# A change to a kernel

A Trainium2 kernel in raw Bass. Each change is traced through the code before it is run; then its result is given, and at the end why.

## The inputs

From the reference program:

~~~python
kernel_name = 'mk_conv_preact_d2_conv_nchw512_r4_0d3fc5'
~~~

The reference program's inputs, by name, type and shape:

~~~text
x: float32 [16, 128, 16, 16]
L0_conv_g_norm: float32 [128]
L0_conv_q_w1: float32 [128, 128]
L0_conv_q_dw: float32 [128, 1, 3, 3]
L0_conv_k_w1: float32 [128, 128]
L0_conv_k_dw: float32 [128, 1, 3, 3]
L0_conv_v_w1: float32 [128, 128]
L0_conv_v_dw: float32 [128, 1, 3, 3]
L0_conv_out_w: float32 [128, 128]
L0_conv_g_out: float32 [128]
L1_conv_w_qkv: float32 [384, 128]
L1_conv_w_dw: float32 [384, 1, 5, 5]
L1_conv_w_pw: float32 [384, 8, 1, 1]
L1_conv_w_proj: float32 [128, 256]
L1_conv_bn_gamma: float32 [128]
L1_conv_bn_beta: float32 [128]
L1_conv_bn_mean: float32 [128]
L1_conv_bn_var: float32 [128]
~~~

## The kernel

This version passes the check below. Parts that the changes do not touch are left out, as marked.

~~~python
from contextlib import ExitStack
import concourse.bass as bass
from concourse import mybir
F32 = mybir.dt.float32
F32R = mybir.dt.float32r
I32 = mybir.dt.int32
ALU = mybir.AluOpType
ACT = mybir.ActivationFunctionType
AX = mybir.AxisListType
P = 128
C = 128
B, HH, WW = 16, 16, 16
NPOS = HH * WW
PAIRS = B // 2
PC = 2 * NPOS
XL, XH = 4, 4
CG = 8
NG = 3 * C // CG
GT = C // CG
NQ = 4
QC = C // NQ
NS = NG // 2
TS = GT // 2
HC = C // 2
UC = NS * CG
US = 256
CHUNK = 8
NC = NS // CHUNK
XQ = 4
QN = B * HH // XQ
GR = (0, 0), (0, 1), (1, 0), (1, 1)
VARIANT = 1, 0, 0, 2
HD0 = 16
HD1 = 8
NH1 = C // HD1
K0, K1 = 3, 5
PITCH = 8
PAD = 16
# ... lines 39 to 42 left out
ROW_QUAD = 0, 1, 3, 2
GN1 = ((0, 2, 8), (2, 5, 10), (5, 8, 13))
KV_AT = 320
TSLOTS = 4
EPS = 1e-5
ATT_EPS = 1e-15
RSQRT_MAGIC = 1595932665.0
N0, N1 = -0.703952253, 0.703952253 * 2.38924456
H0, H1, H2 = 0.375, -1.25, 1.875
def conv_blocks_kernel(nc, x, g_norm, q_w1, q_dw, k_w1, k_dw, v_w1, v_dw, out_w, g_out,
                       w_qkv, w_dw, w_pw, w_proj, bn_gamma, bn_beta, bn_mean, bn_var, out):
    ctx = ExitStack()
    with ctx:
        def sb(name, shape, dt=F32):
            return ctx.enter_context(nc.sbuf_tensor(name, shape, dt))
        def sem(name):
            return ctx.enter_context(nc.semaphore(name))
# ... lines 60 to 68 left out
        zrow0 = cpos0[0:CG, 0:n0]
        zrow1 = xres[0:CG].rearrange("p i n -> p (i n)")[:, 0:n1]
        dwst1 = cpos0[0:CG, n0:n0 + NG * K1 * K1]
        dwst0 = cpos0[0:CG, n0 + NG * K1 * K1:n0 + NG * (K1 * K1 + K0 * K0)]
# ... lines 73 to 77 left out
        wpt = sb("wpt", [P, 2, C])
        w1q = sb("w1q", [P, C])
        pw = sb("pw", [P, NS, CG])
        ident = sb("ident", [P, P])
        mean4 = sb("mean4", [P, P])
# ... lines 83 to 87 left out
        vecs = sb("vecs", [P, 6])
        bn_inv = sb("bn_inv", [P, 1])
        bn_bias = sb("bn_bias", [P, 1])
        gstats = sb("gstats", [P, B, 6])
        gmv = sb("gmv", [P, B, 2])
        gtmp = sb("gtmp", [P, 3, B])
        newt = sb("newt", [P, 3, B])
        gn_s = sb("gn_s", [P, B])
# ... lines 96 to 110 left out
        staging = rings[:, 3:5].rearrange("p r s n -> p (r s n)")
        wst = [staging[:, n * C:(n + 1) * C] for n in range(10)]
        wproj = staging[:, 7 * C:9 * C]
        pwrep = staging[:, 10 * C:13 * C].rearrange("p (t x c) -> p t x c", t=3, x=WW)
        pwst = staging[:, 13 * C:13 * C + 3 * CG].rearrange("p (t c) -> p t c", t=3)
        with nc.sbuf_tensor("cin", [P, NC, XH, XQ, CHUNK, QN], F32) as cin:
# ... lines 117 to 120 left out
        sb("rest_of_cin", [P, NS * XH * B * HH - 2 * PAIRS * XL * C - 2 * PC])
        cpos = [t[:, :].rearrange("p (i x c) -> p i x c", i=PAIRS, x=XL) for t in (cpos0, cpos1, cpos2)]
        banks = ctx.enter_context(nc.psum_tensor("bank", [P, 8, 512], F32))
        bank = [banks[:, n, :] for n in range(8)]
        gn_sums = bank[0], bank[4], bank[7]
        s_x = [sem(f"x_quarter{n}_loaded") for n in range(4)]
# ... lines 127 to 133 stand in the diff
        s_r1 = sem("tap_rows1_in_dram")
        s_t0 = sem("taps0_shifted")
        s_t1 = sem("taps1_shifted")
        s_pool = sem("pool_chain")
        s_ident = sem("identity_ready")
        s_const = sem("block_masks_ready")
        s_mask = sem("small_masks_ready")
        s_bnw = sem("bn_folded")
        s_wt = sem("weights_transposed")
        s_wte = sem("weights_out_of_psum")
# ... lines 144 to 149 stand in the diff
        s_xg0 = sem("a_first_xg_second_image_ready")
        s_xgt = sem("a_xg_transposed")
# ... lines 152 to 156 left out
        s_qkv = sem("qkv_unit_done")
        s_cin = sem("conv_in_unit_ready")
# ... lines 159 to 164 stand in the diff
        s_qm = sem("a_q_max_ready")
        s_qs = sem("a_q_shifted")
# ... lines 167 to 185 left out
        s_q1 = sem("b_q_ready")
# ... lines 187 to 204 left out
        def tile(t, xl):
            return t[:, xl * P:(xl + 1) * P]
# ... lines 207 to 216 left out
        def quad(n):
            return slice(QC * n, QC * (n + 1))
# ... lines 219 to 222 left out
        def half(n):
            return slice(HC * n, HC * (n + 1))
# ... lines 225 to 237 left out
        def odd_quads(queue, g, r, to, q, done):
            frm = to - 1 if r == 0 else (to + 1) % XH
            queue.dma_start(cin[quad(2 * g + r), :, to, q], cin[quad(2 * g + 1 - r), :, frm, q]).then_inc(done, 16)
# ... lines 241 to 251 stand in the diff
            sp.dma_start(rows1, zrow1).then_inc(s_r1, 16)
            def spread(rows, ks, done):
                size = NS * ks * PITCH
                for g in range(2):
                    for r in range(2):
                        for l in range(XL):
                            o = PAD + g * size + ks // 2 - 2 - l + 4 * (1 - r)
                            at = QC * (2 * g + r) + CG * l
                            sp.dma_start(taps[at:at + CG, 0:size], rows[:, o:o + size]).then_inc(done, 16)
            def odd_quads_of_block(b):
                for q in range(XQ - 1):
                    sp.wait_ge(s_cin, 2 * PAIRS * b + 4 * (q + 1))
                    for to in (1, 3):
# ... lines 265 to 271 stand in the diff
                        both_odd_quads(sp, g, r, c)
            sp.wait_ge(s_r0, 16)
            spread(rows0, K0, s_t0)
            odd_quads_of_block(0)
            sp.wait_ge(s_r1, 16)
            sp.wait_ge(s_tn, NS)
            spread(rows1, K1, s_t1)
            odd_quads_of_block(1)
            for i in range(PAIRS):
                for b in range(2):
                    sp.wait_ge(s_y, 2 * i + b + 1)
                    sp.dma_start(out[2 * i + b].rearrange("c h w -> c (h w)"),
                                 ring_b[:, i % 2, b * NPOS:(b + 1) * NPOS]).then_inc(s_out[i % 2], 16)
            for n in range(2):
                sp.wait_ge(s_out[n], 16 * PAIRS)
        @block.gpsimd
        def _(pool):
            g = nc.gpsimd
            links = [0]
            def link(ins):
                links[0] += 1
                ins.then_inc(s_pool, 1)
                pool.wait_ge(s_pool, links[0])
            g.memset(mean4[:, :], 1.0 / 4)
            link(g.memset(ident[:, :], 0.0))
            g.affine_select(out=ident[:, :], in_=ident[:, :], compare_op=ALU.not_equal, fill=1.0,
                            base=0, pattern=[[-1, P]], channel_multiplier=1).then_inc(s_ident, 1)
            def block_diagonal(m, w):
                mw = m[:, :].rearrange("p (n w) -> p n w", w=w)
                link(g.affine_select(out=mw, in_=mw, compare_op=ALU.is_ge, fill=0.0, base=0,
                                     pattern=[[-w, P // w], [0, w]], channel_multiplier=1))
# ... lines 303 to 314 stand in the diff
                pool.wait_ge(s_lmv, n + 1)
                if n >= 1:
                    pool.wait_ge(s_ln, n)
                link(g.tensor_scalar(y.bitcast(I32), w.bitcast(I32), -0.5, RSQRT_MAGIC, ALU.mult, ALU.add))
                link(g.tensor_tensor(out=t, in0=y, in1=y, op=ALU.mult))
# ... lines 320 to 330 left out
                g.tensor_tensor(out=ln_b[:, n % 2, :], in0=less, in1=scale, op=ALU.mult).then_inc(s_ln, 1)
            for i in range(PAIRS):
                layernorm(i)
            def band(n, ks, weight):
                if n >= TSLOTS:
                    pool.wait_ge(s_grp, n - TSLOTS + 1)
                src = taps[:, 0:NS * ks * PITCH].rearrange("p (s k n) -> p s k n", s=NS, k=ks)[:, n % NS]
                dst = tband[:, n % TSLOTS, 0:ks * 3 * QC].rearrange("p (k v z) -> p k v z", k=ks, v=3)[:, :, 0]
                g.tensor_tensor(out=dst.rearrange("p k (x o) -> p k x o", o=CG),
                                in0=src[:, :, 0:XL].unsqueeze(3).broadcast_to([P, ks, XL, CG]),
                                in1=weight.unsqueeze(1).unsqueeze(1).broadcast_to([P, ks, XL, CG]),
                                op=ALU.mult).then_inc(s_tn, 1)
# ... lines 343 to 346 left out
            def q_shift(n):
                pool.wait_ge(s_qm, n + 1)
                g.tensor_tensor(out=heads_q(n), in0=heads_q(n), in1=over_heads(qmax, n),
                                op=ALU.subtract).then_inc(s_qs, 1)
            def q_scale(n):
                pool.wait_ge(s_qr, n + 1)
                g.tensor_tensor(out=heads_q(n), in0=heads_q(n), in1=over_heads(qsum, n),
                                op=ALU.mult).then_inc(s_qn, 1)
            pool.wait_ge(s_t0, 16 * WW)
# ... lines 356 to 378 left out
            for i in range(PAIRS):
# ... lines 380 to 382 left out
                if i == 2:
                    pool.wait_ge(s_t1, 16 * WW)
                    pool.wait_ge(s_wte, 2)
# ... lines 386 to 394 left out
        def _(act):
            a = nc.scalar
            for n, w in enumerate((q_w1, k_w1, v_w1, out_w)):
                act.dma_start(wst[n], w).then_inc(s_w0, 16)
            act.dma_start(vecs[:, 0:1], g_norm.rearrange("(c a) -> c a", a=1)).then_inc(s_w0, 16)
            for t, w in enumerate((q_dw, k_dw, v_dw)):
                n = GT * K0 * K0
                act.dma_start(dwst0[:, t * n:(t + 1) * n].rearrange("c (g k) -> c g k", g=GT),
# ... lines 403 to 414 stand in the diff
            act.wait_ge(s_w0, 16 * 5)
            a.activation(w0t[:, :], bank[0][:, 0:3 * C], ACT.Copy, scale=vecs[:, 0:1])
            a.mul(owt[:, :], bank[0][:, 3 * C:4 * C], 0.5).then_inc(s_wte, 1)
            def normed(n, src, dst):
# ... lines 419 to 435 left out
            def xn(i):
# ... lines 437 to 439 left out
                a.copy(ring_c[:, i % 2, :], bank[2][:, :]).then_inc(s_xn, 1)
            act.wait_ge(s_gn, 1)
            xg(0)
            for step in range(PAIRS + 2):
                if step + 1 < PAIRS:
                    if step + 1 == PAIRS // 2:
                        act.wait_ge(s_gn, 2)
                    xg(step + 1)
                if 0 <= step - 2 < PAIRS:
# ... lines 449 to 456 stand in the diff
                act.wait_ge(s_tn, n + 1)
                dst = tband[:, n % TSLOTS, 0:ks * 3 * QC].rearrange("p (k v z) -> p k v z", k=ks, v=3)
                for e in range(2):
                    last = a.activation(dst[:, :, 1 + e], dst[:, :, 0], ACT.Copy, scale=row_edge[:, e:e + 1])
                last.then_inc(s_tb, 1)
# ... lines 462 to 477 stand in the diff
                                  natural(xin[:, (2 * i + b) * NPOS:(2 * i + b + 1) * NPOS]))
                last.then_inc(s_xp, 1)
# ... lines 480 to 498 left out
            def q_out(i):
                if i >= 2:
                    act.wait_ge(s_o, i - 1)
                a.copy(ring_b[:, i % 2, :], bank[1][:, :]).then_inc(s_qc, 1)
            def k_out(i):
# ... lines 504 to 506 left out
                a.copy(ring_c[:, i % 2, :], bank[2][:, :]).then_inc(s_kp, 1)
            def tanh(i):
                act.wait_ge(s_o, i + 1)
                if i >= 2:
# ... lines 511 to 516 stand in the diff
            def xg1(i):
                act.wait_ge(s_gn, 3 + [i < i1 for i0, i1, _ in GN1].index(True))
# ... lines 519 to 526 left out
            def front1(i):
                act.wait_ge(s_cx, PAIRS) if i < 2 else act.wait_ge(s_kv, i - 1)
                act.wait_ge(s_o, PAIRS) if i < 2 else act.wait_ge(s_v1, i - 1)
                for n in range(2):
                    act.wait_ge(s_cin, 2 * (PAIRS + i) + n + 1)
                    at = slice(n * PC // 2, (n + 1) * PC // 2)
                    ps = unit(n)
                    a.activation(ring_c[:, i % 2, at].rearrange("p (l c) -> p l c", l=XL),
                                 ps[:, :, HC:2 * HC], ACT.Relu)
                    a.copy(ring_b[:, i % 2, at].rearrange("p (l c) -> p l c", l=XL),
                           ps[:, :, 2 * HC:3 * HC]).then_inc(s_vr, 1)
            def raw_q_out(i):
                act.wait_ge(s_qp, i + 1)
                act.wait_ge(s_pr, PAIRS) if i < 2 else act.wait_ge(s_num, i - 1)
                a.activation(ring_d[:, i % 2, :].rearrange("p (b n y) -> p b n y", b=2, y=HH),
                             bank[4][:, :].rearrange("p (n y b) -> p b n y", b=2, y=HH), ACT.Relu).then_inc(s_q1, 1)
            def q_out1(n):
                act.wait_ge(s_qt1, n + 1)
                act.wait_ge(s_num, PAIRS + n - 1)
                to = ring_d[:, n % 2, :].rearrange("p (b l h y) -> p b l h y", b=2, l=XL, h=XH)
                frm = bank[3][:, :].rearrange("p (l h y b) -> p b l h y", l=XL, h=XH, b=2)
# ... lines 548 to 551 left out
            def half_out(i):
                act.wait_ge(s_ot, i + 1)
                a.copy(half0[:, i, :], bank[7][:, :]).then_inc(s_half, 1)
            for step in range(FRONT1 + PAIRS + 4):
# ... lines 556 to 569 left out
                    half_out(n - 4)
                if 0 <= n < PAIRS:
# ... lines 572 to 578 stand in the diff
                    for k in range(2):
                        edges(NS + TSLOTS + k, K1)
            def k_relu(i):
                if i == 0:
                    act.wait_ge(s_ce, NS + 2 * TS)
# ... lines 584 to 595 left out
            def half1_out(i):
# ... lines 597 to 599 left out
                a.copy(half1[:, i % 2, :], bank[7][:, :]).then_inc(s_half, 1)
# ... lines 601 to 607 left out
        def _(dve):
            v = nc.vector
            links = [0]
            def link(ins, meanwhile=None):
                links[0] += 1
                n = links[0]
                ins.then_inc(s_chain, 1)
# ... lines 615 to 623 stand in the diff
                link(v.scalar_tensor_tensor(out=y, in0=t, scalar=N1 / N0, in1=y, op0=ALU.add, op1=ALU.mult), work)
                link(v.tensor_tensor(t, y, y, ALU.mult), work)
                link(v.scalar_tensor_tensor(out=t, in0=t, scalar=N0 * N0, in1=w, op0=ALU.mult, op1=ALU.mult), work)
# ... lines 627 to 648 stand in the diff
                                     op=ALU.add, axis=AX.XY))
                for e in range(2):
                    last = v.tensor_reduce(row_edge[:, e:e + 1],
                                           ident[:, :].rearrange("p (g m) -> p g m", g=2)[:, :, 48 * e:48 * e + 16],
                                           op=ALU.add, axis=AX.XY)
                link(last)
# ... lines 655 to 687 stand in the diff
                if xl == 0:
                    if n >= 1:
                        dve.wait_ge(s_lmv, n)
                    dve.wait_ge(s_xgt, n + 1) if n < PAIRS else dve.wait_ge(s_pr, n - PAIRS + 1)
                return v.bn_stats(lstats[:, xl, :], tile(src, xl))
            def moments(n, src, work, begun=0):
# ... lines 694 to 702 left out
                v.tensor_scalar(lnw[:, n % 2, 1, :], lmv[:, :, 0], -1.0, None, ALU.mult).then_inc(s_lmv, 1)
            def conv_in(n, i, ps):
                o = i % 2 * QN // 2
                v.transpose(cin[:, :, 2 * n, i // 2, :, o:o + QN // 2],
                            ps[:, :, 0:UC].rearrange("p l (s c) -> p s l c", c=CG)).then_inc(s_cin, 1)
            def x_stats(b0, b1):
                for b in range(b0, b1):
                    if b % 4 == 0:
# ... lines 711 to 724 stand in the diff
                    def convert(n, i=step - 3):
                        dve.wait_ge(s_qkv, 2 * i + n + 1)
                        conv_in(n, i, unit(2 + n))
                    work = [lambda n=n: convert(n) for n in range(2)]
                if step < PAIRS:
# ... lines 730 to 745 stand in the diff
                    g = 2 * (n % TS) + q
                    to, frm = cpos[n % NS // TS], bank[set_banks(n) + q]
                    if paired(n):
                        for x in range(2):
                            last = v.transpose(to[half(x), :, :, g * CG:(g + 1) * CG],
# ... lines 751 to 761 left out
            def k_max(i):
                dve.wait_ge(s_kq, i + 1)
                v.tensor_reduce(kneg[:, 2 * i:2 * i + 2],
                                bank[0][:, :].rearrange("p (n y b) -> p b n y", b=2, y=HH),
# ... lines 766 to 773 stand in the diff
                if m >= 0 and m % 2 == 0 and m // 2 < NQ:
# ... lines 775 to 788 left out
            def silu(i):
                dve.wait_ge(s_th, i + 1)
                v.scalar_tensor_tensor(out=ring_d[:, i % 2, :], in0=ring_d[:, i % 2, :], scalar=1.0,
                                       in1=bank[4][:, :], op0=ALU.add, op1=ALU.mult).then_inc(s_sl, 1)
            def x1(i):
                dve.wait_ge(s_zt, i + 1)
                dve.wait_ge(s_xp, i + 1)
                v.scalar_tensor_tensor(out=xres[:, i, :], in0=bank[7][:, :], scalar=vecs[:, 1:2],
                                       in1=xres[:, i, :], op0=ALU.mult, op1=ALU.add).then_inc(s_x1, 1)
# ... lines 798 to 805 left out
            def kv_mask(n):
# ... lines 807 to 812 left out
                v.tensor_tensor(ctxm[:, n % 2, :, C:C + NH1],
                                mask8[:, :].rearrange("p (h d) -> p h d", d=HD1)[:, :, 0].unsqueeze(1).broadcast_to([P, 2, NH1]),
                                kv[:, :, QC:QC + 1].broadcast_to([P, 2, NH1]), ALU.mult).then_inc(s_kvm, 1)
# ... lines 816 to 830 left out
            for step in range(FRONT1 + PAIRS + 1):
                work = []
                n = step - FRONT1
                if 0 <= step - 6 < PAIRS:
                    work.append(lambda: x1(step - 6))
                begun = 0
                for c, (i0, i1, at) in enumerate(GN1[:2]):
                    if step == at + 1 + (c == 0):
                        if 0 <= step - 4 < PAIRS:
# ... lines 840 to 846 stand in the diff
                    left()
                if 0 <= step - 3 < PAIRS:
# ... lines 849 to 854 stand in the diff
                    k_max(step)
                for c, (i0, i1, at) in enumerate(GN1[:2]):
                    if step == at:
                        gn_variance(2 + c, 2 * i0, 2 * (i1 - i0), gn_sums[c])
# ... lines 859 to 867 left out
                i0, i1, at = GN1[2]
# ... lines 869 to 877 stand in the diff
            dve.wait_ge(s_kv, PAIRS - 1)
            for b in range(2):
                last = v.tensor_scalar(ring_v[:, 0, b, :, 0:QC], blocks(cpos[2][:, 0].rearrange("p x c -> p (x c)")),
                                       mask_b[:, b:b + 1], None, ALU.mult)
            last.then_inc(s_vfirst, 1)
            def y(i):
# ... lines 884 to 886 left out
                for b in range(2):
                    v.tensor_tensor(natural(ring_b[:, i % 2, b * NPOS:(b + 1) * NPOS]),
                                    bank[2][:, b * NPOS:(b + 1) * NPOS].rearrange("p (l h y) -> p l h y", l=XL, h=XH),
                                    image3(xres[:, i, :], b), ALU.add).then_inc(s_y, 1)
# ... lines 891 to 899 left out
        def _(pe):
            t_ = nc.tensor
            def transposes(dst, src):
                for xl in range(XL):
                    last = t_.transpose(tile(dst, xl), src(xl), ident[:, :])
                return last
            def product(dst, stationary, moving, start=True, stop=True):
# ... lines 907 to 913 stand in the diff
                        for r in range(2):
                            x = (XL * (2 * n + r) - 2 + l) % WW
                            at = x % XL * P + x // XL * QC
                            o = l % 2 * US
                            last = product(bank[n0 + 2 * n + l // 2][quad(2 * g + r), o:o + UC], rows[:, at:at + QC],
# ... lines 919 to 923 left out
            pe.wait_ge(s_ident, 1)
# ... lines 925 to 927 left out
            last.then_inc(s_wt, 1)
            pe.wait_ge(s_wte, 1)
# ... lines 930 to 934 left out
            def front_units(i):
                pe.wait_ge(s_xn, i + 1)
                for n in range(2):
# ... lines 938 to 944 stand in the diff
                    i = step
# ... lines 946 to 959 left out
                if step == 2:
                    gn_mean(1, 1, B // 2, B // 2, bank[7])
            pe.wait_ge(s_nrm, PAIRS)
            pe.wait_ge(s_bnw, 1)
            pe.wait_ge(s_w, 16 * 8)
            pe.wait_ge(s_cin, 2 * PAIRS)
# ... lines 966 to 974 stand in the diff
                order = [ks // 2] + [k for k in range(ks) if k != ks // 2]
# ... lines 976 to 978 left out
                elif s >= 4:
# ... lines 980 to 987 stand in the diff
                    for j in (0, 2, 1, 3):
                        o = (3 * k + VARIANT[j]) * QC
                        for g in range(2):
                            at = quad(j if n < NS else ROW_QUAD[j])
                            dst = bank[set_banks(n) + g][at, 0:B * HH].rearrange("p (q i n) -> p q i n", q=XQ, i=2)
                            src = cin[half(g), s // CHUNK, j, :, s % CHUNK].rearrange("p q (i n) -> p q i n", i=2)
# ... lines 994 to 997 left out
            def conv_two_sets(m):
                order = [K1 // 2] + [k for k in range(K1) if k != K1 // 2]
# ... lines 1000 to 1002 left out
                if m == 0:
# ... lines 1004 to 1010 stand in the diff
                    for variant, x0, x1 in ((0, 1, 3), (1, 0, 1), (2, 3, 4)):
                        at = (3 * k + variant) * QC
                        for h in range(2):
                            s = 2 * m + h
                            for g in range(2):
                                o = B * HH * (variant == 2)
                                dst = bank[set_banks(NS + 2 * m) + g][quad(2 * h + (variant == 0)), o:o + (x1 - x0) * B * HH]
                                src = cin[half(g), c, x0:x1, :, s % CHUNK].rearrange("p x q (i n) -> p (x q) i n", i=2)
# ... lines 1019 to 1033 left out
            for n in range(NS):
                if n == 2:
                    pe.wait_ge(s_wte, 2)
# ... lines 1037 to 1055 left out
            def attend(i):
# ... lines 1057 to 1059 left out
                    pe.wait_ge(s_sl, i)
                for b in range(2):
# ... lines 1062 to 1067 stand in the diff
                for xl in range(XL):
                    last = product(tile(bank[5 + i % 2], xl), tile(ring_d[:, i % 2, :], xl), owt[:, :])
# ... lines 1070 to 1075 left out
            def qkv1(i):
# ... lines 1077 to 1082 left out
                for n in range(2):
                    if i >= 1:
# ... lines 1085 to 1091 stand in the diff
                    pe.wait_ge(s_ce, 2 * NS - 4)
                else:
                    pe.wait_ge(s_qc1, i)
                transposes(bank[3], lambda xl: cpos[0][:, i, xl]).then_inc(s_qt1, 1)
            def kv_product(n):
# ... lines 1097 to 1112 left out
                for x in range(2 * XL if n < PAIRS else XL):
                    for q in range(NQ):
                        if n < PAIRS:
                            rows, cols = half(q // 2), slice(x * HC + q % 2 * QC, x * HC + q % 2 * QC + QC)
# ... lines 1117 to 1119 left out
                        to = kv_sums(n).rearrange("p b c -> p (b c)")[quad(q)]
# ... lines 1121 to 1123 left out
            def attend1(n):
                pe.wait_ge(s_kvm, n + 1)
                pe.wait_ge(s_q1, n + 1) if n < PAIRS else pe.wait_ge(s_qc1, n - PAIRS + 1)
# ... lines 1127 to 1130 left out
                for b in range(2):
                    for j in range(2):
                        last = product(bank[5 + b][:, j * (C + NH1):(j + 1) * (C + NH1)],
                                       tile(ring_d[:, n % 2, :], 2 * b + j), ctxm[:, n % 2, b, :])
                last.then_inc(s_num, 1)
# ... lines 1136 to 1142 stand in the diff
            def gn_of_block1(c, k):
                i0, i1, _ = GN1[c]
                if k == 0:
                    pe.wait_ge((s_ke, s_sl, s_x1)[c], PAIRS)
                gn_mean(2 + c, k, 2 * i0, 2 * (i1 - i0), gn_sums[c])
            for step in range(FRONT1 + PAIRS + 2):
# ... lines 1149 to 1160 left out
                    context(step - 2)
                if 0 <= step - 1 < PAIRS:
# ... lines 1163 to 1168 stand in the diff
                    gn_of_block1(0, 1)
                if 0 <= n < PAIRS:
# ... lines 1171 to 1191 left out
            pe.wait_ge(s_q1, PAIRS)
# ... lines 1193 to 1241 left out
~~~

## The check

Each version is built for the chip and then run in the instruction-level simulator with its race detector on. The run must end, and the outputs must be finite and agree with the reference within bounds. A version can fail by a data race, a semaphore race, a deadlock, NaN or inf, wrong values, a read of memory that it has not written, or a refusal by the build. The simulator fills memory that was never written with NaN and refuses most reads of bytes that still belong to an earlier tile.

## Change 1, to the kernel above

~~~diff
--- before.py
+++ after.py
@@ -127,7 +127,6 @@
         s_w0 = sem("block0_weights_loaded")
         s_w = sem("other_weights_loaded")
         s_dw = sem("taps_loaded")
-        s_zero = sem("tap_rows_zeroed")
         s_z0 = sem("tap_rows0_ready")
         s_z1 = sem("tap_rows1_ready")
         s_r0 = sem("tap_rows0_in_dram")
@@ -144,6 +143,7 @@
         s_chain = sem("dve_chain")
         s_gnv = sem("gn_operand_ready")
         s_gnp = sem("gn_product_done")
+        s_gnr = sem("gn_sums_out_of_psum")
         s_gn = sem("gn_ready")
         s_xp = sem("residual_ready")
         s_xg = sem("a_xg_ready")
@@ -159,6 +159,7 @@
         s_tn = sem("inner_band_ready")
         s_tb = sem("band_ready")
         s_da = sem("odd_quads_of_first_quarters")
+        s_odd = sem("last_odd_quads_copied_by_engines")
         s_db = [sem(f"last_odd_quads_of_chunk{n}") for n in range(NC)]
         s_grp = sem("conv_sets_done")
         s_ce = sem("conv_banks_free")
@@ -241,11 +242,21 @@
         def both_odd_quads(queue, g, r, c):
             to, frm = (cin[quad(2 * g + n), c, :, XQ - 1] for n in (r, 1 - r))
             queue.dma_start(to[:, 1:4:2], frm[:, 2::-2] if r else frm[:, 0:3:2]).then_inc(s_db[c], 16)
+        def copied_odd_quads(i, to, g, r):
+            frm = to - 1 if r == 0 else (to + 1) % XH
+            o = i % 2 * QN // 2
+            return (cin[quad(2 * g + n), 0, t, XQ - 1, :, o:o + QN // 2] for n, t in ((r, to), (1 - r, frm)))
         @block.sync
         def _(sp):
             for n in range(4):
                 sp.dma_start(xin[:, n * 1024:(n + 1) * 1024].rearrange("p (b n) -> p b n", b=4),
                              x[4 * n:4 * n + 4].rearrange("b c h w -> c b (h w)")).then_inc(s_x[n], 16)
+            sp.dma_start(staging[:, 4 * C:7 * C].rearrange("p (t c) -> p t c", t=3),
+                          w_qkv.rearrange("(t p) c -> p t c", t=3)).then_inc(s_w, 16)
+            sp.dma_start(wproj, w_proj).then_inc(s_w, 16)
+            sp.dma_start(pwst, w_pw.rearrange("(t p) c h w -> p t (c h w)", t=3)).then_inc(s_w, 16)
+            for n, vec in enumerate((g_out, bn_gamma, bn_beta, bn_mean, bn_var)):
+                sp.dma_start(vecs[:, n + 1:n + 2], vec.rearrange("(c a) -> c a", a=1)).then_inc(s_w, 16)
             sp.wait_ge(s_z0, 1)
             sp.dma_start(rows0, zrow0).then_inc(s_r0, 16)
             sp.wait_ge(s_z1, 1)
@@ -265,7 +276,7 @@
                         for g, r in GR:
                             odd_quads(sp, g, r, to, q, s_da)
                 sp.wait_ge(s_cin, 2 * PAIRS * (b + 1))
-                for r in range(2):
+                for r in range(2 * b):
                     both_odd_quads(sp, 0, r, 0)
                 for c in range(1, NC):
                     for g, r in GR:
@@ -303,12 +314,27 @@
                 return g.affine_select(out=mw, in_=mw, compare_op=ALU.is_ge, fill=0.0, base=w - 1,
                                        pattern=[[w, P // w], [0, w]], channel_multiplier=-1)
             block_diagonal(mean4, 4).then_inc(s_const, 1)
-            g.memset(zrow0, 0.0).then_inc(s_zero, 1)
-            g.memset(zrow1, 0.0).then_inc(s_zero, 1)
+            g.memset(zrow0, 0.0)
+            link(g.memset(zrow1, 0.0))
             g.memset(mask16[:, :], float(HD0) ** -0.5)
             link(g.memset(mask8[:, :], 1.0))
             block_diagonal(mask16, HD0)
             block_diagonal(mask8, HD1).then_inc(s_const, 1)
+            def tap_rows():
+                pool.wait_ge(s_dw, 16 * 4)
+                rows = zrow0[:, PAD:PAD + NG * K0 * PITCH].rearrange("c (g s k n) -> c g s k n", g=2, s=NS, k=K0)
+                src = dwst0.rearrange("c (s g k n) -> c g s k n", s=NS, g=2, k=K0)
+                for h in range(2):
+                    last = g.tensor_copy(rows[:, h, :, :, 0:K0], src[:, h, :, :, ::-1])
+                last.then_inc(s_z0, 1)
+                rows = zrow1[:, PAD:PAD + NG * K1 * PITCH].rearrange("c (g t s k n) -> c g t s k n", g=2, t=3, s=TS,
+                                                                    k=K1)
+                src = dwst1.rearrange("c (s g t k n) -> c g t s k n", s=TS, g=2, t=3, k=K1)
+                for h in range(2):
+                    for t in range(3):
+                        last = g.tensor_copy(rows[:, h, t, :, :, 0:K1], src[:, h, t, :, :, ::-1])
+                last.then_inc(s_z1, 1)
+            tap_rows()
             def layernorm(n):
                 y, t = lnt[:, 0, :], lnt[:, 1, :]
                 scale, w, less = ln_s[:, n % 2, :], lnw[:, n % 2, 0, :], lnw[:, n % 2, 1, :]
@@ -403,12 +429,6 @@
                               w.rearrange("(g c) a h w -> c g (a h w)", c=CG)).then_inc(s_dw, 16)
             act.dma_start(dwst1.rearrange("c (g k) -> c g k", g=NG),
                           w_dw.rearrange("(g c) a h w -> c g (a h w)", c=CG)).then_inc(s_dw, 16)
-            act.dma_start(staging[:, 4 * C:7 * C].rearrange("p (t c) -> p t c", t=3),
-                          w_qkv.rearrange("(t p) c -> p t c", t=3)).then_inc(s_w, 16)
-            act.dma_start(wproj, w_proj).then_inc(s_w, 16)
-            act.dma_start(pwst, w_pw.rearrange("(t p) c h w -> p t (c h w)", t=3)).then_inc(s_w, 16)
-            for n, vec in enumerate((g_out, bn_gamma, bn_beta, bn_mean, bn_var)):
-                act.dma_start(vecs[:, n + 1:n + 2], vec.rearrange("(c a) -> c a", a=1)).then_inc(s_w, 16)
             act.wait_ge(s_ident, 1)
             a.activation(kneg[:, 0:1], ident[:, 0:1], ACT.Exp)
             act.wait_ge(s_wt, 1)
@@ -449,8 +469,8 @@
                     xn(step - 2)
                 if 0 <= step - 1 < PAIRS:
                     front_normed(step - 1)
-            def last_odd_quads(b):
-                act.wait_ge(s_cin, 2 * PAIRS * (b + 1))
+            def last_odd_quads_of_block1():
+                act.wait_ge(s_cin, 2 * PAIRS * 2)
                 for r in range(2):
                     both_odd_quads(act, 1, r, 0)
             def edges(n, ks):
@@ -462,16 +482,24 @@
             act.wait_ge(s_mask, 1)
             for n in range(TSLOTS):
                 edges(n, K0)
-            last_odd_quads(0)
+            act.wait_ge(s_cin, 2 * (PAIRS - 1))
+            for to in (1, 3):
+                for h, r in GR:
+                    to_quad, from_quad = copied_odd_quads(PAIRS - 2, to, h, r)
+                    a.copy(to_quad, from_quad).then_inc(s_odd, 1)
+            act.wait_ge(s_cin, 2 * PAIRS)
+            for r in range(2):
+                to_quad, from_quad = copied_odd_quads(PAIRS - 1, 3, 1, r)
+                a.copy(to_quad, from_quad).then_inc(s_odd, 1)
             act.wait_ge(s_wt, 2)
             a.copy(w1t[:, :].rearrange("p (t h e) -> p h t e", t=3, e=HD1),
                    bank[4][:, 0:3 * C].rearrange("p (h t e) -> p h t e", t=3, e=HD1))
             a.copy(w1q[:, :].rearrange("p (g s e) -> p g s e", g=2, e=HD1),
                    bank[4][:, 0:3 * C].rearrange("p (s g t e) -> p g s t e", g=2, t=3, e=HD1)[:, :, :, 0])
             for g in range(2):
-                a.copy(pw[half(g), :, :].rearrange("p (t s) o -> p t s o", t=3),
-                       bank[5][half(g), 0:3 * C].rearrange("p (s g t o) -> p g t s o", s=TS, g=2, t=3)[:, g])
-            a.copy(wpt[:, :, :].rearrange("p t c -> p (t c)"), bank[6][:, 0:2 * C]).then_inc(s_wte, 1)
+                last = a.copy(pw[half(g), :, :].rearrange("p (t s) o -> p t s o", t=3),
+                                  bank[5][half(g), 0:3 * C].rearrange("p (s g t o) -> p g t s o", s=TS, g=2, t=3)[:, g])
+            last.then_inc(s_wte, 1)
             def residual(i):
                 for b in range(2):
                     last = a.copy(image3(xres[:, i, :], b),
@@ -511,6 +539,8 @@
                     act.wait_ge(s_pr, i - 1)
                 a.activation(ring_d[:, i % 2, :], bank[4][:, :], ACT.Tanh, scale=0.5).then_inc(s_th, 1)
             def z_normed(i):
+                if i == 0:
+                    act.wait_ge(s_wt, 3)
                 if i >= 2:
                     act.wait_ge(s_zt, i - 1)
                 normed(PAIRS + i, bank[5 + i % 2][:, :], ring_e[:, i % 2, :])
@@ -572,7 +602,7 @@
                     front1(n)
                     raw_q_out(n)
                 if n == PAIRS - 1:
-                    last_odd_quads(1)
+                    last_odd_quads_of_block1()
                 if 0 <= n - 4 < TSLOTS:
                     edges(NS + n - 4, K1)
                 if n == PAIRS + 1:
@@ -615,9 +645,8 @@
                 if meanwhile:
                     meanwhile.pop(0)()
                 dve.wait_ge(s_chain, n)
-            def rsqrt(dst, var, n, work=None):
+            def rsqrt(dst, n, work=None):
                 w, y, t = newt[:, 0, 0:n], newt[:, 1, 0:n], newt[:, 2, 0:n]
-                link(v.tensor_scalar(w, var, EPS, None, ALU.add), work)
                 link(v.tensor_scalar(y.bitcast(I32), w.bitcast(I32), -0.5, RSQRT_MAGIC, ALU.mult, ALU.add), work)
                 link(v.tensor_tensor(t, y, y, ALU.mult), work)
                 link(v.tensor_tensor(t, t, w, ALU.mult), work)
@@ -627,22 +656,6 @@
                 link(v.tensor_scalar(w, t, N0 * H0, N0 * H1, ALU.mult, ALU.add), work)
                 link(v.tensor_tensor(t, t, w, ALU.mult), work)
                 link(v.scalar_tensor_tensor(out=dst, in0=t, scalar=N0 * H2, in1=y, op0=ALU.add, op1=ALU.mult), work)
-            def tap_rows():
-                dve.wait_ge(s_dw, 16 * 4)
-                dve.wait_ge(s_zero, 1)
-                rows = zrow0[:, PAD:PAD + NG * K0 * PITCH].rearrange("c (g s k n) -> c g s k n", g=2, s=NS, k=K0)
-                src = dwst0.rearrange("c (s g k n) -> c g s k n", s=NS, g=2, k=K0)
-                for g in range(2):
-                    last = v.tensor_copy(rows[:, g, :, :, 0:K0], src[:, g, :, :, ::-1])
-                last.then_inc(s_z0, 1)
-                dve.wait_ge(s_zero, 2)
-                rows = zrow1[:, PAD:PAD + NG * K1 * PITCH].rearrange("c (g t s k n) -> c g t s k n", g=2, t=3, s=TS,
-                                                                    k=K1)
-                src = dwst1.rearrange("c (s g t k n) -> c g t s k n", s=TS, g=2, t=3, k=K1)
-                for g in range(2):
-                    for t in range(3):
-                        last = v.tensor_copy(rows[:, g, t, :, :, 0:K1], src[:, g, t, :, :, ::-1])
-                last.then_inc(s_z1, 1)
             def small_masks():
                 v.tensor_reduce(mask_c[:, :], ident[:, :].rearrange("p (j o) -> p o j", o=CG), op=ALU.add, axis=AX.X)
                 link(v.tensor_reduce(mask_b[:, :], ident[:, :].rearrange("p (h y b) -> p b h y", h=XH, b=2),
@@ -655,33 +668,47 @@
                 for n in range(2):
                     v.tensor_copy(ring_v[:, n, :, :, QC], mask_b[:, :].unsqueeze(2).broadcast_to([P, 2, XL * NQ]))
                 v.tensor_scalar(row_edge[:, :], row_edge[:, :], -1.0, 1.0, ALU.mult, ALU.add).then_inc(s_mask, 1)
-            def fold_batchnorm():
+            def spread_pointwise():
                 dve.wait_ge(s_w, 16 * 8)
                 for t in range(3):
-                    v.tensor_copy(pwrep[:, t], pwst[:, t, :].unsqueeze(1).broadcast_to([P, WW, CG]))
-                rsqrt(bn_inv[:, :], vecs[:, 5:6], 1)
-                link(v.tensor_tensor(bn_bias[:, :], bn_inv[:, :], vecs[:, 2:3], ALU.mult))
-                v.tensor_scalar(wst[9].rearrange("p (g s e) -> p g s e", g=2, e=HD1),
-                                wst[7].rearrange("p (s g e) -> p g s e", g=2, e=HD1), bn_bias[:, :], None, ALU.mult)
-                v.tensor_scalar(wst[8], wst[8], bn_bias[:, :], None, ALU.mult).then_inc(s_bnw, 1)
-                link(v.tensor_tensor(bn_inv[:, :], bn_bias[:, :], vecs[:, 4:5], ALU.mult))
-                v.tensor_tensor(bn_bias[:, :], vecs[:, 3:4], bn_inv[:, :], ALU.subtract)
+                    last = v.tensor_copy(pwrep[:, t], pwst[:, t, :].unsqueeze(1).broadcast_to([P, WW, CG]))
+                last.then_inc(s_bnw, 1)
+            def fold_batchnorm():
+                w, y, t = (newt[:, n, 0:1] for n in range(3))
+                yield link(v.tensor_scalar(w, vecs[:, 5:6], EPS, None, ALU.add))
+                yield link(v.tensor_scalar(y.bitcast(I32), w.bitcast(I32), -0.5, RSQRT_MAGIC, ALU.mult, ALU.add))
+                yield link(v.tensor_tensor(t, y, y, ALU.mult))
+                yield link(v.tensor_tensor(t, t, w, ALU.mult))
+                yield link(v.scalar_tensor_tensor(out=y, in0=t, scalar=N1 / N0, in1=y, op0=ALU.add, op1=ALU.mult))
+                yield link(v.tensor_tensor(t, y, y, ALU.mult))
+                yield link(v.scalar_tensor_tensor(out=t, in0=t, scalar=N0 * N0, in1=w, op0=ALU.mult, op1=ALU.mult))
+                yield link(v.tensor_scalar(w, t, N0 * H0, N0 * H1, ALU.mult, ALU.add))
+                yield link(v.tensor_tensor(t, t, w, ALU.mult))
+                yield link(v.scalar_tensor_tensor(out=bn_inv[:, :], in0=t, scalar=N0 * H2, in1=y,
+                                                  op0=ALU.add, op1=ALU.mult))
+                yield link(v.tensor_tensor(bn_bias[:, :], bn_inv[:, :], vecs[:, 2:3], ALU.mult))
+                yield v.tensor_scalar(wst[9].rearrange("p (g s e) -> p g s e", g=2, e=HD1),
+                                      wst[7].rearrange("p (s g e) -> p g s e", g=2, e=HD1), bn_bias[:, :], None, ALU.mult)
+                yield v.tensor_scalar(wst[8], wst[8], bn_bias[:, :], None, ALU.mult).then_inc(s_bnw, 1)
+                yield link(v.tensor_tensor(bn_inv[:, :], bn_bias[:, :], vecs[:, 4:5], ALU.mult))
+                yield link(v.tensor_tensor(bn_bias[:, :], vecs[:, 3:4], bn_inv[:, :], ALU.subtract))
             def gn_aggregate(c, b0, n):
                 for b in range(b0, b0 + n):
                     last = v.bn_aggr(gmv[:, b, :], gstats[:, b, :])
                 last.then_inc(s_gnv, 1)
             def gn_variance(c, b0, n, ps):
-                m, d = gtmp[:, 0, 0:n], gtmp[:, 1, 0:n]
+                d = gtmp[:, 1, 0:n]
                 dve.wait_ge(s_gnp, 2 * c + 1)
                 dve.wait_ge(s_gnv, 2 * c + 1)
-                link(v.tensor_copy(m, ps[:, 0:n]))
-                link(v.tensor_tensor(d, gmv[:, b0:b0 + n, 0], m, ALU.subtract))
-                link(v.tensor_tensor(d, d, d, ALU.mult))
-                v.tensor_tensor(gmv[:, b0:b0 + n, 1], gmv[:, b0:b0 + n, 1], d, ALU.add).then_inc(s_gnv, 1)
-            def gn_scale(c, b0, n, ps, work=None):
+                v.tensor_copy(gtmp[:, 0, 0:n], ps[:, 0:n])
+                link(v.tensor_tensor(d, gmv[:, b0:b0 + n, 0], ps[:, 0:n], ALU.subtract))
+                v.tensor_tensor(d, d, d, ALU.mult).then_inc(s_gnv, 1)
+            def gn_read(c, n, ps):
                 dve.wait_ge(s_gnp, 2 * c + 2)
-                link(v.tensor_copy(gtmp[:, 2, 0:n], ps[:, B:B + n]))
-                rsqrt(gn_s[:, b0:b0 + n], gtmp[:, 2, 0:n], n, work)
+                v.tensor_scalar(newt[:, 0, 0:n], ps[:, B:B + n], EPS, None, ALU.add).then_inc(s_gnr, 1)
+            def gn_scale(c, b0, n, work=None):
+                dve.wait_ge(s_gnr, c + 1)
+                rsqrt(gn_s[:, b0:b0 + n], n, work)
                 v.scalar_tensor_tensor(out=gn_b[:, b0:b0 + n], in0=gtmp[:, 0, 0:n], scalar=-1.0,
                                        in1=gn_s[:, b0:b0 + n], op0=ALU.mult, op1=ALU.mult).then_inc(s_gn, 1)
             def tile_stats(n, src, xl):
@@ -711,14 +738,17 @@
                         dve.wait_ge(s_x[b // 4], 16)
                     last = v.bn_stats(gstats[:, b, :], xin[:, b * NPOS:(b + 1) * NPOS])
                 return last
+            dve.wait_ge(s_ident, 1)
+            small_masks()
             link(x_stats(0, B // 2))
             gn_aggregate(0, 0, B // 2)
             gn_variance(0, 0, B // 2, bank[7])
-            gn_scale(0, 0, B // 2, bank[7])
+            gn_read(0, B // 2, bank[7])
+            gn_scale(0, 0, B // 2)
             dve.wait_ge(s_gn, 1)
             v.tensor_scalar(image3(ring_a[:, 0, :], 1), natural(xin[:, NPOS:2 * NPOS]), gn_s[:, 1:2], gn_b[:, 1:2],
                             ALU.mult, ALU.add).then_inc(s_xg0, 1)
-            tap_rows()
+            x_stats(B // 2, B - 2)
             for step in range(PAIRS + 3):
                 work = []
                 if 0 <= step - 3 < PAIRS:
@@ -730,16 +760,19 @@
                     moments(step, bank[X_BANKS[step % 3]][:, :], None)
                 for left in work:
                     left()
-                if step == 0:
-                    link(x_stats(B // 2, B))
+                if step == 1:
+                    link(x_stats(B - 2, B))
                     gn_aggregate(1, B // 2, B // 2)
-                if step == 1:
+                if step == 2:
                     gn_variance(1, B // 2, B // 2, bank[7])
-                if step == 2:
-                    gn_scale(1, B // 2, B // 2, bank[7])
-                    dve.wait_ge(s_ident, 1)
-                    small_masks()
-                    fold_batchnorm()
+                    gn_read(1, B // 2, bank[7])
+                    gn_scale(1, B // 2, B // 2)
+                if step == PAIRS + 1:
+                    spread_pointwise()
+            dve.wait_ge(s_cin, 2 * PAIRS)
+            for to, h, r in ((1, 0, 0), (1, 0, 1), (1, 1, 0), (1, 1, 1), (3, 0, 0), (3, 0, 1)):
+                to_quad, from_quad = copied_odd_quads(PAIRS - 1, to, h, r)
+                v.tensor_copy(to_quad, from_quad).then_inc(s_odd, 1)
             def conv_out(n):
                 dve.wait_ge(s_grp, n + 1)
                 for q in range(2):
@@ -766,8 +799,11 @@
                                 op=ALU.max, axis=AX.XY, negate=True).then_inc(s_kn, 1)
             dve.wait_ge(s_r0, 16)
             dve.wait_ge(s_r1, 16)
+            fold = fold_batchnorm()
             for n in range(NS):
                 conv_out(n)
+                if n >= NS - 16:
+                    next(fold, None)
                 if n % 2 == 1 and n // 2 < NQ:
                     q_max(n // 2)
                 m = n - 9
@@ -840,7 +876,8 @@
                             begun = XL - 1
                             work[0:0] = [lambda xl=xl: tile_stats(PAIRS + step - 4, bank[5 + step % 2][:, :], xl)
                                          for xl in range(begun)]
-                        gn_scale(2 + c, 2 * i0, 2 * (i1 - i0), gn_sums[c], work)
+                        gn_read(2 + c, 2 * (i1 - i0), gn_sums[c])
+                        gn_scale(2 + c, 2 * i0, 2 * (i1 - i0), work)
                 if 0 <= step - 4 < PAIRS:
                     moments(PAIRS + step - 4, bank[5 + step % 2][:, :], work, begun)
                 for left in work:
@@ -849,6 +886,9 @@
                     silu(step - 3)
                 if 0 <= step - 2 < PAIRS:
                     ctx_mask(step - 2)
+                if step == 2:
+                    dve.wait_ge(s_wt, 3)
+                    v.tensor_copy(wpt[:, :, :].rearrange("p t c -> p (t c)"), bank[6][:, 0:2 * C]).then_inc(s_wte, 1)
                 if 0 <= step - 6 < PAIRS:
                     x1_stats(step - 6)
                 if 1 <= step < PAIRS:
@@ -869,9 +909,11 @@
                 if step == at:
                     gn_variance(4, 2 * i0, 2 * (i1 - i0), gn_sums[2])
                 if step == at + 1:
-                    gn_scale(4, 2 * i0, 2 * (i1 - i0), gn_sums[2])
+                    gn_read(4, 2 * (i1 - i0), gn_sums[2])
                 if 0 <= n - 1 < PAIRS:
                     attn_div(n - 1)
+                if step == at + 1:
+                    gn_scale(4, 2 * i0, 2 * (i1 - i0))
             for n in range(NS, 2 * NS):
                 conv_out(n)
             dve.wait_ge(s_ce, 2 * NS)
@@ -907,7 +949,11 @@
                 return t_.matmul(dst, stationary, moving, start=start, stop=stop, skip_group_check=True)
             def gn_mean(c, k, b0, n, ps):
                 pe.wait_ge(s_gnv, 2 * c + k + 1)
-                product(ps[:, B * k:B * k + n], mean4[:, :], gmv[:, b0:b0 + n, k]).then_inc(s_gnp, 1)
+                if k == 0:
+                    product(ps[:, 0:n], mean4[:, :], gmv[:, b0:b0 + n, 0])
+                    product(ps[:, B:B + n], mean4[:, :], gmv[:, b0:b0 + n, 1], stop=False).then_inc(s_gnp, 1)
+                else:
+                    product(ps[:, B:B + n], mean4[:, :], gtmp[:, 1, 0:n], start=False).then_inc(s_gnp, 1)
             def units(n, rows, w, n0):
                 for l in range(XL):
                     for g in range(2):
@@ -938,7 +984,7 @@
                     if i >= 1:
                         pe.wait_ge(s_cin, 2 * (i - 1) + n + 1)
                     if i == 0 and n == 1:
-                        pe.wait_ge(s_gn, 2)
+                        pe.wait_ge(s_gnr, 2)
                     units(n, ring_c[:, i % 2, :], w0t, 4).then_inc(s_qkv, 1)
             for step in range(PAIRS + 3):
                 if step < PAIRS:
@@ -966,9 +1012,7 @@
             for n in range(3):
                 t_.transpose(tile(bank[4], n), wst[4 + n], ident[:, :])
             for n in range(3):
-                product(tile(bank[5], n), pwrep[:, n].rearrange("p x c -> p (x c)"), ident[:, :])
-            for n in range(2):
-                last = t_.transpose(tile(bank[6], n), wst[9 - n], ident[:, :])
+                last = product(tile(bank[5], n), pwrep[:, n].rearrange("p x c -> p (x c)"), ident[:, :])
             last.then_inc(s_wt, 1)
             def conv(n, ks):
                 s, band = n % NS, tband[:, n % TSLOTS, :]
@@ -980,8 +1024,9 @@
                     pe.wait_ge(s_ce, n - 3)
                 if n == 0:
                     pe.wait_ge(s_da, (XQ - 1) * 16 * 8)
-                if s % CHUNK == 0:
-                    pe.wait_ge(s_db[s // CHUNK], (n // NS + 1) * 16 * 4)
+                    pe.wait_ge(s_odd, 2 * 8)
+                if n in (CHUNK, 2 * CHUNK):
+                    pe.wait_ge(s_db[n // CHUNK], 16 * 4)
                 for k in order:
                     dy = k - ks // 2
                     lo, hi = max(0, -dy), min(HH, HH - dy)
@@ -1004,7 +1049,7 @@
                     pe.wait_ge(s_da, 2 * (XQ - 1) * 16 * 8)
                 c = 2 * m // CHUNK
                 if 2 * m % CHUNK == 0:
-                    pe.wait_ge(s_db[c], 2 * 16 * 4)
+                    pe.wait_ge(s_db[c], (2 if c else 1) * 16 * 4)
                 for k in order:
                     dy = k - K1 // 2
                     lo, hi = max(0, -dy), min(HH, HH - dy)
@@ -1062,6 +1107,8 @@
                     last = product(image(bank[4][:, :], b), ctxm[:, i % 2, b, 0:C], image(ring_b[:, i % 2, :], b))
                 last.then_inc(s_o, 1)
             def project(i):
+                if i == 0:
+                    pe.wait_ge(s_wte, 3)
                 pe.wait_ge(s_sl, i + 1)
                 if i >= 2:
                     pe.wait_ge(s_nrm, PAIRS + i - 1)
@@ -1085,7 +1132,7 @@
                         pe.wait_ge(s_vr, 2 * i - 1 + n)
                     units(n, ring_a[:, i % 2, :], w1t, 0).then_inc(s_qkv, 1)
             def raw_q(i):
-                pe.wait_ge(s_q1, i) if i else pe.wait_ge(s_gn, 4)
+                pe.wait_ge(s_q1, i) if i else pe.wait_ge(s_gnr, 4)
                 product(bank[4][:, :], w1q[:, :], ring_a[:, i % 2, :]).then_inc(s_qp, 1)
             def q_transpose1(i):
                 if i == 0:
@@ -1136,7 +1183,7 @@
             def o_transpose(n):
                 pe.wait_ge(s_div, n + 1)
                 if n == 0:
-                    pe.wait_ge(s_gn, 5)
+                    pe.wait_ge(s_gnr, 5)
                 else:
                     pe.wait_ge(s_half, n)
                 transposes(bank[7], lambda xl: tile(ring_e[:, n % 2, :], xl)).then_inc(s_ot, 1)
@@ -1163,6 +1210,11 @@
                     k_back(step - 1)
                 if 1 <= step < PAIRS:
                     kq_transpose(step)
+                if step == 1:
+                    pe.wait_ge(s_bnw, 2)
+                    for n in range(2):
+                        last = t_.transpose(tile(bank[6], n), wst[9 - n], ident[:, :])
+                    last.then_inc(s_wt, 1)
                 if step == GN1[0][2]:
                     gn_of_block1(0, 0)
                 if step == GN1[0][2] + 1:
~~~

### Trace

1. Hunks in order.
 - Semaphores: `s_zero` goes; `s_gnr` and `s_odd` come.
 - `copied_odd_quads`: `cin` chunk 0, last quarter.
 - SP: takes over the eight `s_w` loads; sends no chunk-0 last-quarter DMAs in block 0.
 - Pool: `tap_rows` moves here, on `zrow0`, `zrow1`, `dwst0`, `dwst1`, `s_z0`, `s_z1`.
 - ACT: ten DMAs go, two of them with the call `last_odd_quads(0)`; ten copies signal `s_odd`; the `wpt` copy goes; `z_normed(0)` waits `s_wt` 3; a rename.
 - DVE: `rsqrt` loses its first op; `fold_batchnorm` becomes a generator; `spread_pointwise`, `gn_read` and new `gn_variance`; `small_masks` and statistics move; six copies; the `wpt` copy at step 2; `gn_read` in block 1.
 - PE: `gn_mean` accumulates in PSUM; waits move to `s_gnr`; `wst[9]` and `wst[8]` are transposed at step 1; waits on `s_odd`, `s_db`, `s_wte` 3.

2. SP loads. `w_qkv`, `wproj`, `pwst` and five vectors make 8 increments of 16, and `dve.wait_ge(s_w, 16 * 8)` and the PE wait still match. Only SP increments it, and each wait is for the full total. The destinations are disjoint from `wst[0..3]`, which ACT loads.

3. Pool tap rows. Is the first memset complete before its copy? `g.memset(zrow0, 0.0)` precedes `link(g.memset(zrow1, 0.0))`. The Trainium skill warns that Pool order does not order different Q7 cores; these tiles have partitions 0..7, all of core 0, and the link waits on the later instruction of that core. Two further linked instructions follow. `pool.wait_ge(s_dw, 16 * 4)` matches four loads, none of which depends on Pool. The copies are SBUF to SBUF with three free dimensions. SP waits `s_z0` and `s_z1`, both incremented on the last copy. No wait on `s_zero` is left.

4. Odd quads of chunk 0. `QN` = 64, so `o` is 0 for i = 6 and 32 for i = 7; quarter 3 is `i // 2` for both. For to=1, r=0 the source is t=0 in the other quad; to=1, r=1 gives t=2; to=3 gives 2 and 0. These equal the DMA's `0:3:2` and `2::-2`. ACT waits `s_cin` 14, which is pair 6 complete, and makes 2×4 = 8 copies; after 16 it makes (3,1,0) and (3,1,1). DVE makes the other six. Total 16, as `pe.wait_ge(s_odd, 2 * 8)`. Two engines increment it, but the wait is for the whole sum, so no subset can meet it. Each operand has 32 partitions and starts on a quadrant.

5. Counts on `s_db`. Block 0: chunks 1 and 2 get four DMAs each, 64; `n in (CHUNK, 2 * CHUNK)` waits 64 at 8 and 16. Block 1: chunk 0 gets two from SP (`range(2 * b)`) and two from ACT, 64 in all, since block 0 gave none; chunks 1 and 2 reach 128. `(2 if c else 1) * 16 * 4` matches. Could an unpaired block 1 set start a chunk through `conv(n)`, where the wait is now dropped? `conv` still has a branch for `n >= NS`, but its calls are in left-out lines. `conv_two_sets(0)` covers the start of chunk 0, and the retained test with `c` covers later chunks if its calls reach them. This stays unproved by printed lines.

6. GroupNorm on PE. k=0 writes columns 0..n, then columns 16..16+n, each with `start=True`. By the Trainium skill's PSUM page the second start clears bits over the bank but not data, so the mean survives. The bits of columns 16.. are set by it. k=1 uses `start=False` and adds mean4·d² to mean4·var, which is the old sum. Does another start hit that bank between them? Block 0, c=1, bank 7: `front_units(0)` n=1 waits `s_gnr` 2. Block 1, c=2, bank 0: the qkv work needs `xg1(0)`, which waits `s_gn` 3. Bank 4: k=0 waits `s_sl` at PAIRS, and `raw_q(0)` waits `s_gnr` 4. Bank 7: `o_transpose(0)` waits `s_gnr` 5. No printed line intervenes.

7. GroupNorm on DVE. `gtmp[:, 0]` is copied, and `d` reads the same PSUM, one PSUM input. The link orders `d` before its square; `s_gnv` becomes 2c+2 on the square, which PE waits for. `gn_read` waits `s_gnp` 2c+2, writes `newt[:, 0]` and raises `s_gnr` to c+1; `gn_scale` waits exactly that. For c=2 the read and scale are at step 10, ahead of `gn_variance(3)` in that step, so `gtmp[:, 0]` is not overwritten early. `rsqrt` has nine links, at least the three queued `tile_stats`, so `begun` remains true.

8. Moved statistics. `x_stats(8, 14)` waits `s_x[2]` and `s_x[3]`; `x_stats(14, 16)` needs no new wait. The aggregate moves to DVE step 1 after `moments(1)`, the variance to step 2. Would PE's `gn_mean(1, 0)` block the step 1 transposes? Its place is left out. At the end of PE step 1 it is safe; `gn_mean(1, 1)` at step 2 then has `s_gnv` 4 after `moments(2)`, whose transposes precede it. At step 0 it would be a cycle, but nothing printed puts it there.

9. Fold. The generator has 15 yields; n = 8..23 gives 16 calls, so it finishes. `wst[9]` is written at n=19 and `wst[8]` with `s_bnw` 2 at n=20, after `bn_bias` is linked. The overwrite of `bn_bias` at n=22 follows a linked op. `newt` is not named by the printed conv work. The first `s_bnw` comes from `spread_pointwise` at step 9 of 0..10, and PE waits 1 before reading `pwrep`.

10. Life of the staging. Columns 7C are in `ring_d` slot 1, 8C and 9C in `ring_e` slot 0. `z_normed(0)` is the printed writer of `ring_e` slot 0 and waits `s_wt` 3. `tanh(1)` writes slot 1 of `ring_d` after `s_o` 2, which needs DVE work that follows the conv loop. `s_wt` goes 1, 2, 3, and all three increments are PE's.

11. Bank 6. PE writes it at step 1 after `s_bnw` 2, which alone does not cover `conv_out(23)`. Is that read finished? `k_back(0)` stands before it and depends on the key maximum; the loop's `k_max` begins at 1, so `k_max(0)` precedes the loop, in left-out lines, presumably after the last `conv_out`. DVE copies `wpt` at step 2 after `s_wt` 3; `project(0)` waits `s_wte` 3, so `project(1)` cannot overwrite bank 6 first. The waits go PE 1, DVE 2, PE project: no cycle. `s_wte` 2 comes after ACT has read banks 4 and 5, before PE's n=2 set.

12. Early `small_masks` waits `s_ident` and writes masks and the `QC` column of `ring_v`. Its definition is left out, but no printed earlier write names it.

13. Weighing. No printed line gives a certain fault. The riskiest access is the bank 6 transpose at step 1, whose closing line `dve.wait_ge(s_wt, 3)` with `pe.wait_ge(s_wte, 3)` covers the later side; the earlier side leans on unseen ordering, as do steps 5 and 8. A race there would be the first failure, but a pass is the forecast.

Verdict before the run: it passes the check (chance of passing: 75 in 100).

### Result

The version deadlocked.

~~~text
DeadlockException: Deadlock detected!
simulate(): machine quiescent with 18 timeline(s) still parked — deadlock:
  core 0 I-1079: parked on SemWait { wait: SyncWait { sync_type: semaphore, id: 154, ant_name: Some("a_k_back_transposed"), wait_mode: sem_ge_imm, wait_value: Some(2), wait_reg: None }, receive_overhead_ns: 8 }
  core 0 I-140: parked on SemWait { wait: SyncWait { sync_type: semaphore, id: 135, ant_name: Some("conv_in_unit_ready"), wait_mode: sem_ge_imm, wait_value: Some(20), wait_reg: None }, receive_overhead_ns: 0 }
  core 0 I-1910: parked on SemWait { wait: SyncWait { sync_type: semaphore, id: 157, ant_name: Some("a_ctx_done"), wait_mode: sem_ge_imm, wait_value: Some(1), wait_reg: None }, receive_overhead_ns: 7 }
  core 0 I-3695: parked on SemWait { wait: SyncWait { sync_type: semaphore, id: 165, ant_name: Some("b_xg_ready"), wait_mode: sem_ge_imm, wait_value: Some(2), wait_reg: None }, receive_overhead_ns: 12 }
  core 0 I-516: parked on SemWait { wait: SyncWait { sync_type: semaphore, id: 157, ant_name: Some("a_ctx_done"), wait_mode: sem_ge_imm, wait_value: Some(1), wait_reg: None }, receive_overhead_ns: 35 }
[cut]
~~~

## Trying a fix

The listing is cut after five of 18 timelines. "a_ctx_done" stands at 0, and "a_k_back_transposed" wants 2, so PE likely stopped between `k_back(0)` and `context(0)`. The wait for "b_xg_ready" 2 is then likely PE's, from `qkv1(1)`, far too early. The change's step 1 block loops `for n in range(2)` in the body that later tests `if 0 <= n < PAIRS`. That `n`, likely `step - FRONT1` and negative at step 1, is left as 1, so `qkv1(1)` is emitted then. Its operand waits on work behind `context(0)`: a cycle, with SP's "conv_in_unit_ready" 20 downstream. The repair must leave the step's `n` unchanged; renaming the new loop's variable does this and keeps the transposes where they are. The other printed new loops do not rebind a step's `n`.

~~~diff
--- before.py
+++ after.py
@@ -1213,6 +1213,6 @@
                 if step == 1:
                     pe.wait_ge(s_bnw, 2)
-                    for n in range(2):
-                        last = t_.transpose(tile(bank[6], n), wst[9 - n], ident[:, :])
+                    for slot in range(2):
+                        last = t_.transpose(tile(bank[6], slot), wst[9 - slot], ident[:, :])
                     last.then_inc(s_wt, 1)
                 if step == GN1[0][2]:
~~~

With `n` untouched, step 1 emits only its own work and PE reaches `context(0)`, which frees DVE at `ctx_mask(0)` and then the `wpt` copy. The two transposes, their operands and `s_wt` 3 stay as they were, and no count or space changes. The deadlock may have hidden later faults: the accumulated GroupNorm sums of block 1 have not yet run. A pass is likelier than not. Chance of passing: 80 in 100.

The patched version passed the check.

The run confirms that renaming the variable removes the hang: the patch changes nothing but the value that `n` holds after the block. The PE lines that set `n`, call `qkv1` and wait for "b_xg_ready" are left out, so that the parked wait stands in `qkv1(1)` remains an inference. The patch cures the fault: it adds no wait and gives up no part of the change or its overlap. The race and value checks found nothing in the block 1 sums or at bank 6. The patched version was not run on a chip.

## Why change 1 failed

The rule is Python scoping, visible in the code: a `for` statement has no scope of its own, so after the loop its variable keeps its last value until it is assigned again. The kernel is unrolled in Python, so a changed `n` changes which instructions are emitted. Before the change these two transposes stood ahead of the step loop, where the same `for n in range(2):` could not reach a step's `n`.

The misordered waits are in the emitted program, so a chip would hang too (not run); the Trainium skill names unsatisfiable semaphore waits as a cause of hangs.

The trace in hindsight. Step 11 went wrong. It followed the waits around `last = t_.transpose(tile(bank[6], n), wst[9 - n], ident[:, :])` and concluded "no cycle", assuming that the inserted block changed only the instructions it emits. It never asked what `for n in range(2):` does to the surrounding Python scope. The printed PE loop shows, a few lines below, `if 0 <= n < PAIRS:`, in the body of `for step in range(FRONT1 + PAIRS + 2):`. That was enough to suspect the stall before any run.

Step 13 then forecast a pass, which was wrong, and ranked a bank 6 race as the first likely failure, which neither run shows. Step 3 miscounts: three linked instructions, not two, stand between the link on `zrow1` and `tap_rows()` (the memset of `mask8` and one in each of the two `block_diagonal` calls), which does not weaken its conclusion.

The deciding counts of steps 4, 5, 7 and 9 hold: 16 for `s_odd`, 64 for `s_db`, 15 yields against 16 calls, nine links in `rsqrt`. Step 8's worry about the place of `gn_mean(1, 0)` and step 5's about `conv(n)` were left open, not named as faults; the patched version has the same lines there and passed.

To carry over. When a change puts a Python `for` loop inside an unrolled step loop, check whether its variable is already in use in that scope and is read again before its next assignment, and evaluate those later reads with the leftover value.
